# A change to a kernel

A Trainium2 kernel in Tile for eight cores. Each change is traced through the code before it is run; then its result is given, and at the end why.

## The inputs

From the reference program:

~~~python
kernel_name = 'mk_seq_preln_d1_jaxref_r8_ccb9d7'
~~~

The reference program's inputs, by name, type and shape, before any split over the cores:

~~~text
L0_attn_x: bfloat16 [4, 256, 256]
L0_attn_wq: bfloat16 [2048, 256]
L0_attn_wk: bfloat16 [512, 256]
L0_attn_wv: bfloat16 [512, 256]
L0_attn_wo: bfloat16 [256, 2048]
L0_ffn_W1: bfloat16 [1024, 256]
L0_ffn_W2: bfloat16 [256, 1024]
L0_ffn_W3: bfloat16 [1024, 256]
~~~

## The kernel

This version passes the check below.

~~~python
import itertools
import numpy as np
import ml_dtypes
import concourse.bass as bass
from concourse import mybir
BF = mybir.dt.bfloat16
F32 = mybir.dt.float32
AF = mybir.ActivationFunctionType
ALU = mybir.AluOpType
def input_shard_spec():
    g = ("core_b", "hbm")
    every = ("core_a", "core_b", "hbm")
    return {
        "L0_attn_x": ("core_a", None, None),
        "L0_attn_wq": (g, None),
        "L0_attn_wk": (g, None),
        "L0_attn_wv": (g, None),
        "L0_attn_wo": (None, g),
        "L0_ffn_W1": (every, None),
        "L0_ffn_W2": (every, None),
        "L0_ffn_W3": (every, None),
    }
def _hadamard(n):
    h = np.ones((1, 1), np.float32)
    while h.shape[0] < n:
        h = np.block([[h, h], [h, -h]])
    return h
def _constants():
    bf = ml_dtypes.bfloat16
    c = {}
    pos = np.arange(256, dtype=np.float64)
    inv = 1.0 / 10000.0 ** (np.arange(0, 128, 2, dtype=np.float64) / 128)
    ang = np.concatenate([inv, inv])[:, None] * pos[None, :]
    c["trig"] = np.concatenate([np.cos(ang), np.sin(ang)], axis=1)
    h8 = _hadamard(8)
    mix = np.zeros((32, 4, 2, 8, 32), np.float32)
    for g in range(2):
        for al in range(4):
            for a in range(8):
                mix[:, al, g, a, :] = h8[a, 2 * al + g] * np.eye(32) / 32.0
    fold = np.zeros((128, 144), np.float32)
    for r in range(8):
        for p in range(16):
            fold[16 * r + p, 32 * (r // 4) + p + 16] = 1.0
    c["late"] = np.concatenate([mix.reshape(128, 512), _hadamard(128), fold, fold / 4.0], axis=1)
    diff = pos[None, :] - pos[:128, None]
    masks = np.zeros((8, 128, 1024), np.float64)
    for core in range(8):
        for h in range(4):
            lam = 2.0 ** (-8.0 * (4 * (core % 4) + h + 1) / 16)
            masks[core, :, 256 * h:256 * h + 256] = np.where(diff >= 0, np.exp(-lam * np.maximum(diff, 0)), 0.0)
    c["mask"] = masks
    return {k: np.ascontiguousarray(v).astype(bf) for k, v in c.items()}
def kernel(tc, ins, outs):
    nc = tc.nc
    consts = {k: nc.inline_tensor(v, name="kc_" + k) for k, v in _constants().items()}
    pid = nc.sync.partition_id()
    groups = [list(range(8))]
    x_in = ins["L0_attn_x"]
    out_rows = outs[0].rearrange("b s d -> (b s) d")
    with (
        tc.sbuf_pool(name="sb", bufs=1) as sb,
        tc.psum_pool(name="ps", bufs=1) as ps,
    ):
        def S(shape, dt, name):
            return sb.tile(shape, dt, name=name)
        ring = itertools.cycle(range(6))
        def P(shape, dt, name, bank=None):
            bank = next(ring) if bank is None else bank
            return ps.tile(shape, dt, name=name, tag=f"bank{bank}", bufs=1)
        x_sb = [S([128, 2, 256], BF, f"x_sb{b}") for b in range(2)]
        xp = [S([128, 2, 256], BF, f"xp{b}") for b in range(2)]
        part = [S([128, 2, 256], BF, f"part{b}") for b in range(2)]
        parts = [S([128, 2, 256], BF, f"parts{b}") for b in range(2)]
        fino = [S([64, 256], BF, f"fino{b}") for b in range(2)]
        fin = [S([128, 4, 256], BF, f"fin{b}") for b in range(2)]
        ident_t = S([128, 128], BF, "ident")
        ident = ident_t[:]
        trig_t = S([128, 2, 256], BF, "trig")
        trig = trig_t[:]
        late = S([128, 928], BF, "late")
        mix = late[:, 0:512].rearrange("p (g c) -> p g c", g=2)
        had = late[:, 512:640]
        fold = late[:, 640:784]
        fold4 = late[:, 784:928]
        core_t = S([128, 1024], BF, "core_t")
        mask = core_t[:].rearrange("p (h c) -> p h c", h=4)
        wq = S([128, 4, 256], BF, "wq")
        wk = S([128, 256], BF, "wk")
        wv = S([128, 256], BF, "wv")
        wo = S([128, 2, 512], BF, "wo")
        w1 = S([128, 256], BF, "w1")
        w3 = S([128, 256], BF, "w3")
        w2 = S([128, 2, 128], BF, "w2")
        agi = S([128, 512], BF, "agi")
        ag = S([128, 8, 512], BF, "ag")
        ag2 = S([128, 8, 256], BF, "ag2")
        hid = [S([128, 8, 128], BF, f"hid{b}") for b in range(2)]
        xc2 = [S([128, 256], BF, f"xc2{b}") for b in range(2)]
        dg = [S([128, 64], BF, f"dg{b}") for b in range(2)]
        agi2 = S([128, 256], BF, "agi2")
        half = S([128, 4], F32, "half")
        warm = S([128, 512], BF, "warm")
        wqT = S([128, 2, 4, 128], BF, "wqT")
        wkT = S([128, 2, 128], BF, "wkT")
        wvT = S([128, 2, 128], BF, "wvT")
        woT = S([128, 4, 256], BF, "woT")
        xnT = S([128, 2, 512], BF, "xnT")
        ET = mybir.EngineType
        with (
            tc.collective(
                replica_groups=groups, shared_outs=[t[:] for t in (ag, ag2, *xp, *parts, *fin)], sems=9
            ) as cc,
            tc.manual_schedule(engines={ET.PE, ET.Activation, ET.DVE, ET.Pool, ET.SP}),
        ):
            sems = iter(cc.sems)
            def send(dst, src, **kw):
                sem = next(sems)
                inc = cc.remote_dma_broadcast_einops(dst, src, remote_sem=sem, **kw)
                cc.wait_inc(sem, inc, acquire=[dst])
            pending = {}
            def send_piece(key, dsts, piece, src, last, **kw):
                if key not in pending:
                    pending[key] = [next(sems), 0]
                pending[key][1] += cc.remote_dma_broadcast_einops(piece, src, remote_sem=pending[key][0], **kw)
                if last:
                    cc.wait_inc(*pending[key], acquire=[d[:] for d in dsts])
            nc.vector.memset(warm[:], 0.0)
            nc.vector.memset(wk[:, 0:1], 0.0)
            nc.vector.memset(half[:], -0.5)
            nc.sync.dma_start(out=x_sb[0][:], in_=x_in[0].rearrange("(h p) d -> p h d", p=128))
            nc.scalar.dma_start(out=wk[:], in_=ins["L0_attn_wk"][:, :])
            nc.scalar.preload_act_table_set("silu_and_others")
            wq_in = ins["L0_attn_wq"].rearrange("(h e) d -> e h d", e=128)
            for hp in range(2):
                nc.sync.dma_start(out=wq[:, 2 * hp:2 * hp + 2], in_=wq_in[:, 2 * hp:2 * hp + 2])
            nc.sync.dma_start(out=x_sb[1][:], in_=x_in[1].rearrange("(h p) d -> p h d", p=128))
            nc.sync.dma_start(out=wv[:], in_=ins["L0_attn_wv"][:, :])
            for c in range(2):
                nc.sync.dma_start(out=trig_t[:, c], in_=consts["trig"][:, 256 * c:256 * c + 256])
            my_mask = consts["mask"][bass.ds(pid, 1)].rearrange("o p c -> (o p) c")
            for c in (slice(0, 512), slice(512, 1024)):
                nc.sync.dma_start(out=core_t[:, c], in_=my_mask[:, c])
            nc.gpsimd.memset(ident, 1.0)
            nc.gpsimd.affine_select(
                out=ident, in_=ident, pattern=[[-1, 128]], compare_op=ALU.is_equal, fill=0.0, base=0,
                channel_multiplier=1,
            )
            nc.gpsimd.dma_start(out=w1[:], in_=ins["L0_ffn_W1"][:, :])
            nc.gpsimd.dma_start(out=w3[:], in_=ins["L0_ffn_W3"][:, :])
            nc.gpsimd.dma_start(
                out=w2[:], in_=ins["L0_ffn_W2"].rearrange("d (a g p) -> (d a) g p", g=2, p=128)
            )
            nc.gpsimd.dma_start(out=late[:], in_=consts["late"][:, :])
            for b in range(2):
                nc.gpsimd.memset(xc2[b][64:128], 0.0)
                nc.gpsimd.memset(dg[b][64:128], 0.0)
                nc.gpsimd.memset(hid[b][:, :, 64:128], 0.0)
            for k in range(2):
                nc.sync.dma_start(out=wo[:, k], in_=ins["L0_attn_wo"][128 * k:128 * k + 128, :])
            spin_t = P([128, 512], F32, "spin", bank=6)
            def spin(n, cols=512):
                for _ in range(n):
                    nc.tensor.matmul(spin_t[:, 0:cols], warm[:, 0:128], warm[:, 0:cols], start=True, stop=True)
            mv_t = S([128, 4, 2], F32, "mv")
            ve_t, rs_t, rsq_t = [S([128, 4], F32, n) for n in ("ve", "rs", "rsq")]
            ln = []
            for b in range(2):
                two = slice(2 * b, 2 * b + 2)
                ln.append(dict(
                    st=S([128, 2, 6], F32, f"st{b}"), mv=mv_t[:, two], rs=rs_t[:, two], rs2=rsq_t[:, two],
                    xn=S([128, 2, 256], BF, f"xn{b}"), nm=S([128, 1], F32, f"nm{b}"),
                ))
            def ln1_stats(b, hs=(0, 1)):
                t = ln[b]
                for h in hs:
                    nc.vector.bn_stats(out=t["st"][:, h, :], in_=x_sb[b][:, h, :])
            def ln1_aggr(b, h):
                t = ln[b]
                nc.vector.bn_aggr(out=t["mv"][:, h, :], in_=t["st"][:, h, :])
            def ln1_mean(b):
                junk = S([128, 256], BF, f"junk{b}")
                nc.scalar.activation(
                    junk[:], x_sb[b][:, 1, :], AF.Identity, scale=-1.0 / 256, accum_out=ln[b]["nm"][:]
                )
            def ln1_scales():
                nc.gpsimd.tensor_scalar(out=ve_t[:], in0=mv_t[:, :, 1], scalar1=1e-5, scalar2=None, op0=ALU.add)
                nc.gpsimd.tensor_tensor(out=rs_t[:], in0=ve_t[:], in1=half[:], op=ALU.pow)
                nc.gpsimd.tensor_tensor(out=rsq_t[:], in0=rs_t[:], in1=rs_t[:], op=ALU.mult)
            def ln1_center(b):
                t = ln[b]
                nc.vector.tensor_scalar(
                    out=t["xn"][:, 0, :], in0=x_sb[b][:, 0, :], scalar1=t["mv"][:, 0, 0:1], scalar2=None,
                    op0=ALU.subtract,
                )
                mean, op = (t["nm"][:], ALU.add) if b == 0 else (t["mv"][:, 1, 0:1], ALU.subtract)
                nc.vector.tensor_scalar(
                    out=t["xn"][:, 1, :], in0=x_sb[b][:, 1, :], scalar1=mean, scalar2=None, op0=op
                )
            def x_transpose(b, pX):
                for h in range(2):
                    for dh in range(2):
                        nc.tensor.transpose(
                            pX[dh][:, 128 * h:128 * h + 128], ln[b]["xn"][:, h, 128 * dh:128 * dh + 128], ident
                        )
            kr = [S([128, 2, 256], BF, f"kr{b}") for b in range(2)]
            qr = [S([128, 2, 4, 256], BF, f"qr{b}") for b in range(2)]
            kk = [S([128, 2, 256], BF, f"kk{b}") for b in range(2)]
            qq = [S([128, 4, 256], BF, f"qq{b}") for b in range(2)]
            v = [S([128, 2, 128], BF, f"v{b}") for b in range(2)]
            def proj_k(b):
                pk = P([128, 256], F32, f"pk{b}")
                for dh in range(2):
                    nc.tensor.matmul(
                        pk[:], wkT[:, dh], xnT[:, dh, 256 * b:256 * b + 256], start=dh == 0, stop=dh == 1
                    )
                nc.scalar.copy(kk[b][:, 0], pk[:])
                nc.scalar.copy(kk[b][0:64, 1], pk[64:128])
                nc.scalar.mul(kk[b][64:128, 1], pk[0:64], -1.0)
            def proj_q(b, hp):
                proj_q_out(b, hp, proj_q_mm(b, hp))
            def proj_q_mm(b, hp):
                pq = P([128, 2, 256], F32, f"pq{b}{hp}")
                for u in range(2):
                    for dh in range(2):
                        nc.tensor.matmul(
                            pq[:, u], wqT[:, dh, 2 * hp + u], xnT[:, dh, 256 * b:256 * b + 256],
                            start=dh == 0, stop=dh == 1,
                        )
                return pq
            def proj_q_out(b, hp, pq):
                nc.scalar.copy(qq[b][:, 2 * hp:2 * hp + 2], pq[:])
            def proj_v(b):
                pv = P([128, 2, 128], F32, f"pv{b}")
                for jt in range(2):
                    for dh in range(2):
                        c = 256 * b + 128 * jt
                        nc.tensor.matmul(
                            pv[:, jt], xnT[:, dh, c:c + 128], wvT[:, dh], start=dh == 0, stop=dh == 1
                        )
                return pv
            def proj_v_out(b, pv):
                for jt in range(2):
                    nc.scalar.mul(v[b][:, jt], pv[:, jt], ln[b]["rs2"][:, jt:jt + 1])
            def rope_k(b):
                kc = S([128, 2, 256], BF, f"kc{b}")
                ks = S([128, 2, 256], BF, f"ks{b}")
                for n, dst in ((0, kc), (1, ks)):
                    nc.vector.tensor_tensor(
                        out=dst[:], in0=kk[b][:], in1=trig[:, n:n + 1, :].to_broadcast([128, 2, 256]), op=ALU.mult
                    )
                nc.vector.tensor_tensor(out=kr[b][:, 0], in0=kc[:, 0], in1=ks[:, 1], op=ALU.subtract)
                nc.vector.tensor_tensor(out=kr[b][:, 1], in0=kc[:, 1], in1=ks[:, 0], op=ALU.add)
            def rope_q(b, hp, n, eng):
                u = slice(2 * hp, 2 * hp + 2)
                eng.tensor_tensor(
                    out=qr[b][:, n, u], in0=qq[b][:, u], in1=trig[:, n:n + 1, :].to_broadcast([128, 2, 256]),
                    op=ALU.mult,
                )
            p0 = [S([128, 4, 256], BF, f"p0{b}") for b in range(2)]
            p1 = [S([128, 4, 128], BF, f"p1{b}") for b in range(2)]
            oT = [S([128, 4, 256], BF, f"oT{b}") for b in range(2)]
            s0 = {}
            def scores_mm(b, hp, bank=None):
                u = slice(2 * hp, 2 * hp + 2)
                s0[b, hp] = P([128, 2, 256], F32, f"s0{b}{hp}", bank=bank)
                for n in range(2):
                    nc.tensor.matmul(s0[b, hp][:], kr[b][:, n, 0:128], qr[b][:, n, u], start=n == 0, stop=n == 1)
            def scores_mask(b, hp):
                u = slice(2 * hp, 2 * hp + 2)
                nc.vector.tensor_tensor(out=p0[b][:, u], in0=s0[b, hp][:], in1=mask[:, u], op=ALU.mult)
            def scores_late(b):
                s1 = P([128, 4, 128], F32, f"s1{b}")
                for n in range(2):
                    nc.tensor.matmul(
                        s1[:], kr[b][:, n, 128:256], qr[b][:, n, :, 128:256], start=n == 0, stop=n == 1
                    )
                if b == 0:
                    s1c = S([128, 4, 128], BF, f"s1c{b}")
                    nc.scalar.copy(s1c[:], s1[:])
                    return lambda: nc.gpsimd.tensor_tensor(out=p1[b][:], in0=s1c[:], in1=mask[:, :, 0:128], op=ALU.mult)
                else:
                    nc.vector.tensor_tensor(out=p1[b][:], in0=s1[:], in1=mask[:, :, 0:128], op=ALU.mult)
            po = {}
            def values_a(b):
                for hp in range(2):
                    po[b, hp] = P([128, 2, 256], F32, f"po{b}{hp}")
                    nc.tensor.matmul(
                        po[b, hp][:], v[b][:, 0], p0[b][:, 2 * hp:2 * hp + 2], start=True, stop=False
                    )
            def values_b(b):
                for hp in range(2):
                    nc.tensor.matmul(
                        po[b, hp][:, :, 128:256], v[b][:, 1], p1[b][:, 2 * hp:2 * hp + 2], start=False, stop=True
                    )
                nc.scalar.copy(oT[b][:, 0:2], po[b, 0][:])
                nc.vector.tensor_copy(oT[b][:, 2:4], po[b, 1][:])
            def out_proj(b, t):
                py = P([128, 256], F32, f"py{b}{t}")
                for h in range(4):
                    nc.tensor.matmul(
                        py[:], oT[b][:, h, 128 * t:128 * t + 128], woT[:, h], start=h == 0, stop=h == 3
                    )
                rs = ln[b]["rs"][:, t:t + 1]
                if t == 0:
                    nc.vector.tensor_scalar(out=part[b][:, t], in0=py[:], scalar1=rs, scalar2=None, op0=ALU.mult)
                else:
                    nc.scalar.mul(part[b][:, t], py[:], rs)
            def exchange(b, t):
                send(parts[b][:, t], part[b][:, t], rearrange="R (S p) f -> S (R p) f")
            w2v = ag2[:].rearrange("p r (a d) -> p r a d", a=8)
            xcT = [S([128, 2, 64], BF, f"xcT{b}") for b in range(2)]
            xn2T = [S([128, 2, 64], BF, f"xn2T{b}") for b in range(2)]
            px = [None, None]
            gates = {}
            def fold_x(b):
                px[b] = P([128, 256], F32, f"px{b}", bank=tail["px"][b])
                for t in range(2):
                    nc.tensor.matmul(
                        px[b][:], fold4[:, 16 - 16 * t:144 - 16 * t], xp[b][:, t], start=t == 0, stop=False
                    )
            def fold_in(b):
                for t in range(2):
                    nc.tensor.matmul(
                        px[b][:], fold[:, 16 - 16 * t:144 - 16 * t], parts[b][:, t], start=False, stop=t == 1
                    )
            ln2_t = []
            for b in range(2):
                ln2_t.append((
                    S([64, 6], F32, f"st2{b}"), S([64, 2], F32, f"mv2{b}"), S([64, 1], F32, f"rv2{b}"),
                    xc2[b], dg[b],
                ))
            def ln2_stats(b):
                nc.vector.bn_stats(out=ln2_t[b][0][:], in_=px[b][0:64])
            def ln2_aggr(b):
                nc.vector.bn_aggr(out=ln2_t[b][1][:], in_=ln2_t[b][0][:])
            rs2 = [S([64, 1], F32, f"rs2{b}") for b in range(2)]
            def ln2_root(b):
                _, mv2, rv2, _, _ = ln2_t[b]
                nc.vector.tensor_scalar(out=rv2[:], in0=mv2[:, 1:2], scalar1=1e-5, scalar2=None, op0=ALU.add)
                nc.gpsimd.tensor_tensor(out=rs2[b][:], in0=rv2[:], in1=half[0:64, 0:1], op=ALU.pow)
            def ln2_center(b):
                _, mv2, _, xc2, _ = ln2_t[b]
                nc.scalar.activation(xc2[0:64], px[b][0:64], AF.Identity, bias=mv2[:, 0:1], scale=-1.0)
            def ln2_diag(b):
                nc.vector.tensor_scalar(
                    out=dg[b][0:64], in0=ident[0:64, 0:64], scalar1=rs2[b][:], scalar2=None, op0=ALU.mult
                )
            def ln2_turn(b, plain):
                xc2, dg = ln2_t[b][3:5]
                key = "pC" if plain else "pN"
                if key not in gates:
                    gates[key] = P([128, 2, 2, 64], F32, key, bank=tail[key])
                pN = gates[key][:, b]
                for dh in range(2):
                    nc.tensor.matmul(
                        pN[:, dh], xc2[:, 128 * dh:128 * dh + 128], ident[:, 0:64] if plain else dg[:],
                        start=True, stop=True,
                    )
            def ln2_turned(b, plain):
                dst, src = (xcT if plain else xn2T)[b][:], gates["pC" if plain else "pN"][:, b]
                if plain and b == 0:
                    nc.scalar.mul(dst, src, -1.0)
                else:
                    nc.vector.tensor_scalar(out=dst, in0=src, scalar1=-1.0, scalar2=None, op0=ALU.mult)
            def ffn_up(b, n, some=range(8)):
                if (b, n) not in gates:
                    gates[b, n] = P([128, 8, 64], F32, f"pg{b}{n}", bank=tail["pg"][b][n])
                src = (xn2T, xcT)[n][b]
                for a in some:
                    for dh in range(2):
                        c = 256 * n + 128 * dh
                        nc.tensor.matmul(gates[b, n][:, a], ag[:, a, c:c + 128], src[:, dh], start=dh == 0, stop=dh == 1)
            sg = [S([128, 8, 64], BF, f"sg{b}") for b in range(2)]
            def ffn_silu(b, lo, hi):
                nc.scalar.activation(sg[b][:, lo:hi], gates[b, 0][:, lo:hi], AF.Silu)
            lin = [S([128, 8, 64], BF, f"lin{b}") for b in range(2)]
            def ffn_mix(b, lo, hi):
                nc.vector.tensor_tensor(
                    out=hid[b][:, lo:hi, 0:64], in0=sg[b][:, lo:hi], in1=lin[b][:, lo:hi], op=ALU.mult
                )
            xr = [S([64, 256], F32, f"xr{b}") for b in range(2)]
            pf = {}
            def ffn_down(b, c):
                pf[b, c] = P([128, 4, 32], F32, f"pf{b}{c}", bank=tail["pf"][b][c])
                for a in range(8):
                    nc.tensor.matmul(
                        pf[b, c][:], hid[b][:, a], w2v[:, 4 * c:4 * c + 4, a, :], start=a == 0, stop=a == 7
                    )
            def ffn_out(b, c):
                cols = slice(128 * c, 128 * c + 128)
                nc.vector.scalar_tensor_tensor(
                    out=fino[b][:, cols], in0=pf[b, c][0:64].rearrange("p r d -> p (r d)"), scalar=rs2[b][:],
                    in1=xr[b][:, cols], op0=ALU.mult, op1=ALU.add,
                )
                send_piece(
                    ("fin", b), [fin[b]], fin[b][:, :, cols], fino[b][:, cols], c == 1,
                    repeat="R (t p) f -> S (R p) t f", sizes={"t": 4, "p": 16},
                )
            def store(b):
                for pair in range(2):
                    base = 512 * pair + 256 * b
                    nc.sync.dma_start(
                        out=out_rows[base:base + 256].rearrange("(h p) d -> p h d", p=128),
                        in_=fin[b][:, 2 * pair:2 * pair + 2],
                    )
            spin(5)
            ln1_mean(0)
            ln1_stats(0, [0])
            ln1_aggr(0, 0)
            ln1_center(0)
            pK = P([128, 2, 128], BF, "pK")
            pT = [P([128, 2, 2, 128], BF, f"pT{hp}") for hp in range(2)]
            def turn_wq(hp):
                for dh in range(2):
                    for u in range(2):
                        nc.tensor.transpose(
                            pT[hp][:, dh, u, :], wq[:, 2 * hp + u, 128 * dh:128 * dh + 128], ident
                        )
            turn_wq(0)
            for dh in range(2):
                nc.tensor.transpose(pK[:, dh, :], wk[:, 128 * dh:128 * dh + 128], ident)
            nc.scalar.copy(wkT[:], pK[:])
            pX = [P([128, 256], BF, f"pX0{dh}") for dh in range(2)]
            x_transpose(0, pX)
            ln1_stats(0, [1])
            ln1_stats(1, [0])
            ln1_aggr(0, 1)
            nc.scalar.copy(xnT[:, 0, 0:256], pX[0][:])
            nc.vector.tensor_copy(xnT[:, 1, 0:256], pX[1][:])
            nc.scalar.copy(wqT[:, :, 0:2], pT[0][:])
            ln1_stats(1, [1])
            turn_wq(1)
            nc.scalar.copy(wqT[:, 0, 2:4], pT[1][:, 0])
            proj_k(0)
            ln1_aggr(1, 0)
            ln1_aggr(1, 1)
            ln1_center(1)
            pq00 = proj_q_mm(0, 0)
            pX1 = P([128, 2, 256], BF, "pX1")
            x_transpose(1, [pX1[:, 0], pX1[:, 1]])
            nc.scalar.copy(xnT[:, :, 256:512], pX1[:])
            nc.vector.tensor_copy(wqT[:, 1, 2:4], pT[1][:, 1])
            pVW = P([128, 6, 128], BF, "pVW", bank=7)
            def turn_ffn(w, at):
                for dh in range(2):
                    nc.tensor.transpose(pVW[:, at + dh], w[:, 128 * dh:128 * dh + 128], ident)
            turn_ffn(wv, 0)
            proj_q_out(0, 0, pq00)
            proj_q(0, 1)
            turn_ffn(w1, 2)
            turn_ffn(w3, 4)
            proj_k(1)
            proj_q(1, 0)
            proj_q(1, 1)
            ln1_scales()
            for b in range(2):
                send_piece(
                    "x", xp, xp[b][:], x_sb[b][:], b == 1, rearrange="R (S p) t f -> S (R p) t f"
                )
            rope_k(0)
            rope_q(0, 0, 0, nc.vector)
            rope_q(0, 0, 1, nc.vector)
            rope_q(0, 1, 0, nc.vector)
            rope_q(0, 1, 1, nc.gpsimd)
            scores_mm(0, 0)
            nc.scalar.copy(wvT[:], pVW[:, 0:2])
            pO = P([128, 4, 2, 128], BF, "pO", bank=6)
            for h in range(4):
                for k in range(2):
                    nc.tensor.transpose(pO[:, h, k], wo[:, k, 128 * h:128 * h + 128], ident)
            nc.scalar.copy(agi[:], pVW[:, 2:6].rearrange("p a c -> p (a c)"))
            scores_mm(0, 1)
            rope_k(1)
            rope_q(1, 0, 0, nc.vector)
            rope_q(1, 1, 0, nc.vector)
            scores_mask(0, 0)
            rope_q(1, 0, 1, nc.gpsimd)
            late0_mask = scores_late(0)
            pv0 = proj_v(0)
            rope_q(1, 1, 1, nc.gpsimd)
            scores_mm(1, 0)
            pv1 = proj_v(1)
            send(ag[:], agi[:], repeat="R p f -> S p R f")
            late0_mask()
            proj_v_out(0, pv0)
            scores_mask(0, 1)
            scores_mm(1, 1, bank=7)
            proj_v_out(1, pv1)
            scores_mask(1, 0)
            scores_mask(1, 1)
            scores_late(1)
            values_a(0)
            nc.scalar.copy(woT[:, 0:2], pO[:, 0:2].rearrange("p h k c -> p h (k c)"))
            nc.scalar.copy(woT[:, 2:4], pO[:, 2:4].rearrange("p h k c -> p h (k c)"))
            values_b(0)
            values_a(1)
            values_b(1)
            y = [next(ring) for _ in range(6)]
            tail = dict(
                px=[y[0], y[1]], pN=y[2], pC=7, pg=[[y[3], y[4]], [y[5], 6]], pf=[[7, y[3]], [y[4], y[2]]],
            )
            out_proj(0, 0)
            exchange(0, 0)
            out_proj(0, 1)
            exchange(0, 1)
            out_proj(1, 0)
            exchange(1, 0)
            out_proj(1, 1)
            exchange(1, 1)
            fold_x(0)
            fold_in(0)
            ln2_stats(0)
            ln2_aggr(0)
            pM = P([128, 256], F32, "pM", bank=7)
            for g in range(2):
                nc.tensor.matmul(pM[:], w2[:, g], mix[:, g], start=g == 0, stop=g == 1)
            wm = S([128, 256], BF, "wm")
            nc.scalar.copy(wm[:], pM[:])
            ln2_center(0)
            ln2_root(0)
            fold_x(1)
            fold_in(1)
            ln2_stats(1)
            pH = P([128, 256], F32, "pH", bank=6)
            nc.tensor.matmul(pH[:], had, wm[:], start=True, stop=True)
            nc.scalar.copy(agi2[:], pH[:])
            send(ag2[:], agi2[:], repeat="R p f -> S p R f")
            ln2_turn(0, True)
            ln2_turned(0, True)
            ln2_diag(0)
            ln2_aggr(1)
            ln2_turn(0, False)
            ln2_root(1)
            ln2_center(1)
            ln2_turned(0, False)
            nc.scalar.copy(xr[0][:], px[0][0:64])
            ffn_up(0, 1)
            ln2_turn(1, True)
            nc.scalar.copy(lin[0][:], gates[0, 1][:])
            ffn_up(0, 0)
            ln2_diag(1)
            ln2_turned(1, True)
            ln2_turn(1, False)
            ln2_turned(1, False)
            for lo in (0, 4):
                ffn_silu(0, lo, lo + 4)
                ffn_mix(0, lo, lo + 4)
            ffn_up(1, 1)
            nc.scalar.copy(lin[1][:], gates[1, 1][:])
            ffn_up(1, 0)
            ffn_silu(1, 0, 4)
            ffn_silu(1, 4, 8)
            nc.scalar.copy(xr[1][:], px[1][0:64])
            ffn_down(0, 0)
            ffn_mix(1, 0, 4)
            ffn_mix(1, 4, 8)
            ffn_out(0, 0)
            ffn_down(0, 1)
            ffn_out(0, 1)
            store(0)
            for c in range(2):
                ffn_down(1, c)
                ffn_out(1, c)
            store(1)
~~~

## The check

Each version is built for the chip and then run in the instruction-level simulator with its race detector on. The run must end, and the outputs must be finite and agree with the reference within bounds. A version can fail by a data race, a semaphore race, a deadlock, NaN or inf, wrong values, a read of memory that it has not written, or a refusal by the build. The simulator fills memory that was never written with NaN and refuses most reads of bytes that still belong to an earlier tile. Tile gives a tile its slot at its first write; tiles of one tag take their slots in the order in which the code first writes them, while other ready work may be reordered; a deadlock over slots is found when the kernel is built.

## Change 1, to the kernel above

~~~diff
--- before.py
+++ after.py
@@ -99,6 +99,7 @@
         xc2 = [S([128, 256], BF, f"xc2{b}") for b in range(2)]
         dg = [S([128, 64], BF, f"dg{b}") for b in range(2)]
         agi2 = S([128, 256], BF, "agi2")
+        turned = S([128, 128], BF, "turned")
         half = S([128, 4], F32, "half")
         warm = S([128, 512], BF, "warm")
         wqT = S([128, 2, 4, 128], BF, "wqT")
@@ -152,6 +153,7 @@
                 out=w2[:], in_=ins["L0_ffn_W2"].rearrange("d (a g p) -> (d a) g p", g=2, p=128)
             )
             nc.gpsimd.dma_start(out=late[:], in_=consts["late"][:, :])
+            nc.gpsimd.memset(turned[:, 64:128], 0.0)
             for b in range(2):
                 nc.gpsimd.memset(xc2[b][64:128], 0.0)
                 nc.gpsimd.memset(dg[b][64:128], 0.0)
@@ -363,17 +365,22 @@
                     nc.scalar.mul(dst, src, -1.0)
                 else:
                     nc.vector.tensor_scalar(out=dst, in0=src, scalar1=-1.0, scalar2=None, op0=ALU.mult)
-            def ffn_up(b, n, some=range(8)):
-                if (b, n) not in gates:
-                    gates[b, n] = P([128, 8, 64], F32, f"pg{b}{n}", bank=tail["pg"][b][n])
+            def ffn_up(b, n):
                 src = (xn2T, xcT)[n][b]
-                for a in some:
+                for a in range(8):
+                    lo = a if n else a % 4
+                    if lo == 0:
+                        banks = tail["pg"][b][n]
+                        width = 8 if n else 4
+                        pg = gates[b, n, a // width] = P(
+                            [128, width, 64], F32, f"pg{b}{n}{a}", bank=banks[a // width]
+                        )
                     for dh in range(2):
                         c = 256 * n + 128 * dh
-                        nc.tensor.matmul(gates[b, n][:, a], ag[:, a, c:c + 128], src[:, dh], start=dh == 0, stop=dh == 1)
+                        nc.tensor.matmul(pg[:, lo], ag[:, a, c:c + 128], src[:, dh], start=dh == 0, stop=dh == 1)
             sg = [S([128, 8, 64], BF, f"sg{b}") for b in range(2)]
             def ffn_silu(b, lo, hi):
-                nc.scalar.activation(sg[b][:, lo:hi], gates[b, 0][:, lo:hi], AF.Silu)
+                nc.scalar.activation(sg[b][:, lo:hi], gates[b, 0, lo // 4][:], AF.Silu)
             lin = [S([128, 8, 64], BF, f"lin{b}") for b in range(2)]
             def ffn_mix(b, lo, hi):
                 nc.vector.tensor_tensor(
@@ -381,12 +388,23 @@
                 )
             xr = [S([64, 256], F32, f"xr{b}") for b in range(2)]
             pf = {}
-            def ffn_down(b, c):
+            def ffn_down(b, c, some=range(8)):
+                if (b, c) not in pf:
+                    pf[b, c] = P([128, 4, 32], F32, f"pf{b}{c}", bank=tail["pf"][b][c])
+                for a in some:
+                    nc.tensor.matmul(
+                        pf[b, c][:], hid[b][:, a], w2v[:, 4 * c:4 * c + 4, a, :], start=a == 0, stop=a == 7
+                    )
+            def ffn_down_turned(b, c):
+                pt = P([128, 64], F32, f"pt{b}{c}", bank=tail["pt"])
+                for a in range(8):
+                    nc.tensor.matmul(
+                        pt[:], w2v[:, 4 * c:4 * c + 4, a, :], hid[b][:, a, 0:64], start=a == 0, stop=a == 7
+                    )
+                nc.scalar.copy(turned[:, 0:64], pt[:])
+            def ffn_turn_back(b, c):
                 pf[b, c] = P([128, 4, 32], F32, f"pf{b}{c}", bank=tail["pf"][b][c])
-                for a in range(8):
-                    nc.tensor.matmul(
-                        pf[b, c][:], hid[b][:, a], w2v[:, 4 * c:4 * c + 4, a, :], start=a == 0, stop=a == 7
-                    )
+                nc.tensor.matmul(pf[b, c][:], turned[:], ident, start=True, stop=True)
             def ffn_out(b, c):
                 cols = slice(128 * c, 128 * c + 128)
                 nc.vector.scalar_tensor_tensor(
@@ -498,7 +516,7 @@
             values_b(1)
             y = [next(ring) for _ in range(6)]
             tail = dict(
-                px=[y[0], y[1]], pN=y[2], pC=7, pg=[[y[3], y[4]], [y[5], 6]], pf=[[7, y[3]], [y[4], y[2]]],
+                px=[y[0], y[1]], pN=y[2], pC=7, pg=[[[y[3], 6], [y[4]]], [[y[5], y[2]], [6]]], pf=[[7, y[5]], [y[4], 6]], pt=y[3],
             )
             out_proj(0, 0)
             exchange(0, 0)
@@ -537,7 +555,7 @@
             nc.scalar.copy(xr[0][:], px[0][0:64])
             ffn_up(0, 1)
             ln2_turn(1, True)
-            nc.scalar.copy(lin[0][:], gates[0, 1][:])
+            nc.scalar.copy(lin[0][:], gates[0, 1, 0][:])
             ffn_up(0, 0)
             ln2_diag(1)
             ln2_turned(1, True)
@@ -547,7 +565,8 @@
                 ffn_silu(0, lo, lo + 4)
                 ffn_mix(0, lo, lo + 4)
             ffn_up(1, 1)
-            nc.scalar.copy(lin[1][:], gates[1, 1][:])
+            nc.scalar.copy(lin[1][:, 0:4], gates[1, 1, 0][:, 0:4])
+            nc.vector.tensor_copy(lin[1][:, 4:8], gates[1, 1, 0][:, 4:8])
             ffn_up(1, 0)
             ffn_silu(1, 0, 4)
             ffn_silu(1, 4, 8)
@@ -556,10 +575,13 @@
             ffn_mix(1, 0, 4)
             ffn_mix(1, 4, 8)
             ffn_out(0, 0)
-            ffn_down(0, 1)
+            ffn_down_turned(0, 1)
+            ffn_down(1, 0, range(6))
+            ffn_turn_back(0, 1)
             ffn_out(0, 1)
+            ffn_down(1, 0, range(6, 8))
+            ffn_out(1, 0)
             store(0)
-            for c in range(2):
-                ffn_down(1, c)
-                ffn_out(1, c)
+            ffn_down(1, 1)
+            ffn_out(1, 1)
             store(1)
~~~

### Trace

1. Diff, hunk by hunk.
 - Adds `turned` [128,128] bf16 in SBUF, 256 B per partition.
 - Adds a Pool memset of `turned[:, 64:128]`.
 - `ffn_up` loses `some`. For n=0 it makes two [128,4,64] tiles, for n=1 one [128,8,64] tile. `gates` keys become (b, n, half), and `ffn_silu` reads the half tile.
 - `ffn_down` gains `some`. `ffn_down_turned`, using `tail["pt"]`, and `ffn_turn_back` are new.
 - `tail` banks: pg00=[y3,6], pg01=[y4], pg10=[y5,y2], pg11=[6], pf=[[7,y5],[y4,6]], pt=y3.
 - `lin[0]` reads the new key. `lin[1]` is split between ACT and DVE.
 - The end order becomes turned(0,1), down(1,0) a=0..5, turn back, out(0,1), down a=6..7, out(1,0), store(0), down/out(1,1), store(1).

2. `turned`: who writes it? Pool writes columns 64..127, and `nc.scalar.copy(turned[:, 0:64], pt[:])` writes 0..63. The only reader is `ffn_turn_back`, called once, after both. All 128 columns and 128 partitions are covered. It is written once, so no reuse hazard exists. Growth of 256 B is small. Tile orders the Pool write, the ACT write and the PE read.

3. `ffn_up(b, 0)` by hand.
 - a=0: lo=0, width 4, `banks[0]`, tile pg{b}00.
 - a=3: lo=3, same tile.
 - a=4: lo=0, `banks[4 // 4]` = `banks[1]`, tile pg{b}04.
 - a=7: lo=3.

 For n=1, lo=a, so only a=0 allocates, from `banks[0]`, width 8: 8*64*4 = 2048 B, exactly one bank. Names pg000, pg004, pg010, pg100, pg104 and pg110 are distinct. Each a finishes its dh=0, dh=1 pair before the next `start`, so a later clearing of the bank's bits hits only complete sums.

4. `ffn_silu(b, 4, 8)` reads `gates[b, 0, 1][:]`, [128,4,64], into `sg[b][:, 4:8]`, the same shape. `ffn_silu(b, 0, 4)` uses key 0. `lin[0]` reads `gates[0, 1, 0]`, full width 8. No old two-part key for gates remains, and `pC`/`pN` are string keys.

5. Bank succession: does any new first write on PE need a release that can only come later? PE is in program order.
 - y4: an earlier ring tile, pg010 (freed by the `lin[0]` copy), then pf10. The copy precedes and depends only on `ffn_up(0,1)`.
 - y3: py11, pg000 (freed by silu(0,0,4)), then pt01.
 - Bank 6: pH (freed by the `agi2` copy), pg004 (freed by silu(0,4,8)), pg110 (freed by both `lin[1]` copies), then pf11.
 - y2: py10, pN, then pg104. `pN` has two readers, `ln2_turned(0, False)` and `ln2_turned(1, False)`, both before `ffn_up(1, 0)`, whose `xn2T[1]` needs the second anyway.
 - y5: an earlier ring tile, pg100 (freed by silu(1,0,4)), then pf01.
 - Bank 7: pM, pC, then pf00. The last pC reader is `ln2_turned(1, True)`.

 No displaced tile is touched after its successor's first write.

6. Cross-engine cycle?
 - ACT: silu(0,0,4), silu(0,4,8), `lin[1]` low half, silu(1,*), `xr[1]`, copy to `turned`.
 - DVE: turned(1,False), mix(0,*), `lin[1]` high half, mix(1,*), out(0,0), out(0,1), out(1,0), out(1,1).
 - PE: up(1,1), up(1,0), down(0,0), turned(0,1), down(1,0) a<6, turn back, down a=6,7, down(1,1).

 up(1,1) needs silu(0,4,8), which needs up(0,0), already past. down(1,0) needs mix(1,*), which needs silu(1,*) and both lin halves, all produced by earlier PE work. Turn back needs the ACT copy, which needs `pt`, issued earlier. Every edge points backward in the emitted order, so no cycle forms.

7. `lin[1]` halves: ACT and DVE read one PSUM bank. The Trainium skill says two engines on one bank and quadrant at once collide, reads against reads included. Both read the single tile pg110, and Tile's bank tracker serializes same-bank pairs of two engines within a tensor. `mix(1,0,4)` waits for the ACT half, `mix(1,4,8)` for the DVE half. That closes the conflict.

8. `ffn_down_turned(0, 1)`: stationary `w2v[:, 4:8, a, :]` is [128,4,32], 128 columns; moving `hid[0][:, a, 0:64]` is 64 columns; output `pt` is [128,64]. lhsT.T @ rhs gives pt[(r d), token], summed over a=0..7. Turn back: `turned` is [128 (r d), 128 token], rhs is `ident`, giving pf[token, (r d)], the same layout `ffn_down` made. Tokens 64..127 are zero and never read, since `ffn_out` takes `[0:64]`.

9. Is the strided stationary operand legal? Its partitions come from dim 0, and later dims step 256 and 1 elements inside the `ag2` row, which fits the encoding. All operands are bf16 in SBUF and the output is fp32 in PSUM. The output `pf` [128,4,32] against `ident` [128,128] has equal counts, 128, but a different number of dims. Whether the builder compares shapes or counts is not printed. This is the residual doubt.

10. Interleaved accumulation: pf10 in y4 gets a=0..5 with start only at a=0. Turn back starts in y5, a different bank, so its clearing does not reach y4's bits. Then a=6,7 add and stop. `if (b, c) not in pf` keeps the same tile on the second call. The sum over a is complete.

11. Precision: `turned` rounds the FFN sum to bf16 before scaling and residual. `fino` is bf16 already, so the added error is of one bf16 rounding, on half the columns of b=0.

12. Sends: x 1, ag 1, exchange 4, ag2 1, fin 2, total 9, equal to `sems=9`. Piece order stays (0,0),(0,1),(1,0),(1,1), and fin0 takes its semaphore before fin1. `store(0)` merely moves after the first fin1 piece. It still follows fin0's `wait_inc`, placed at `ffn_out(0, 1)`, and fin1 is another buffer. No increment or wait is added or lost.

13. Weighing: no fault follows from the printed lines. The riskiest new access is the fresh tile on a reused bank, pg104 over pN and pg110 over pg004, closed by the DVE turns and `ffn_silu(0, lo, lo + 4)` preceding them. The matmul's unequal dims and strided weights remain a small build risk. The forecast is that the version passes.

Verdict before the run: it passes the check (chance of passing: 85 in 100).

### Result

The version was refused by the build.

~~~text
AssertionError: matmul: the stationary operand (lhsT) lowers to [[2048, 128], [256, 4], [1, 32]], which must be a [K, M] pattern with exactly one free dimension (got 3 dims including the partition dim); slice or rearrange lhsT so its free dims merge (the compiler back end: "RHS AP can only have one free dimension")
~~~

## Trying a fix

The builder demands one free dimension in a stationary operand, but the reported lhsT has two: four blocks 256 elements apart, each of 32 adjacent elements. They come from `w2v[:, 4 * c:4 * c + 4, a, :]` in the new `ffn_down_turned`: `ag2` has rows of 8 * 256 = 2048 elements, one rank step is 256, and `d` has 32. The old `ffn_down` used that view only as the moving operand; exchanging the operands set off the refusal. The repair can give each `a` its 128 columns contiguously while keeping the (r d) order that the turn back expects. A local SBUF copy of ranks 4 to 7 does this without altering the exchange or the accumulation. The turn back also pairs a three-dimensional output with two-dimensional `ident`; flattening the output removes that mismatch.

~~~diff
--- before.py
+++ after.py
@@ -101,4 +101,5 @@
         agi2 = S([128, 256], BF, "agi2")
         turned = S([128, 128], BF, "turned")
+        w2c = S([128, 8, 128], BF, "w2c")
         half = S([128, 4], F32, "half")
         warm = S([128, 512], BF, "warm")
@@ -396,14 +397,19 @@
                         pf[b, c][:], hid[b][:, a], w2v[:, 4 * c:4 * c + 4, a, :], start=a == 0, stop=a == 7
                     )
+            def pack_w2(c):
+                for r in range(4):
+                    nc.gpsimd.tensor_copy(w2c[:, :, 32 * r:32 * r + 32], w2v[:, 4 * c + r])
             def ffn_down_turned(b, c):
                 pt = P([128, 64], F32, f"pt{b}{c}", bank=tail["pt"])
                 for a in range(8):
                     nc.tensor.matmul(
-                        pt[:], w2v[:, 4 * c:4 * c + 4, a, :], hid[b][:, a, 0:64], start=a == 0, stop=a == 7
+                        pt[:], w2c[:, a], hid[b][:, a, 0:64], start=a == 0, stop=a == 7
                     )
                 nc.scalar.copy(turned[:, 0:64], pt[:])
             def ffn_turn_back(b, c):
                 pf[b, c] = P([128, 4, 32], F32, f"pf{b}{c}", bank=tail["pf"][b][c])
-                nc.tensor.matmul(pf[b, c][:], turned[:], ident, start=True, stop=True)
+                nc.tensor.matmul(
+                    pf[b, c][:].rearrange("p r d -> p (r d)"), turned[:], ident, start=True, stop=True
+                )
             def ffn_out(b, c):
                 cols = slice(128 * c, 128 * c + 128)
@@ -551,4 +557,5 @@
             ln2_turn(0, False)
             ln2_root(1)
+            pack_w2(1)
             ln2_center(1)
             ln2_turned(0, False)
~~~

Each `w2c[:, a]` is 128 adjacent bf16 columns, so the stationary operand has one free dimension. The four Pool copies cover all of `w2c` and read `ag2` after its acquired arrival. They follow the `ag2` send in program order, so no waiting cycle across cores arises. SBUF grows by 2048 B per partition. The build may have hidden a later fault in bank reuse or interleaving, but the recounted order shows none. Chance of passing: 87 in 100.

The patched version passed the check.

The run confirms that the build accepts `w2c[:, a]` as the stationary operand and that the four Pool copies are ordered; the patched version was not run on a chip. The patch cures the fault and keeps the turned product. It gives up 2048 B per partition and puts four copies on Pool, and the turned product now waits for them. The need of the flattened `pf` output is not proven.

## Why change 1 failed

The deciding rule comes from the message: lhsT must be a [K, M] pattern with exactly one free dimension. The two free dims of the slice would merge only if the rank step equalled the length of a block, and it does not. Before the change the same slice stood in `ffn_down` as the moving operand, with `hid[b][:, a]` stationary. That place protected it, since the build accepts two free dims there.

On a chip. The build refuses this version, so no program exists and nothing reaches a chip.

The trace in hindsight. Step 9 went wrong. It asked about the strided stationary operand, computed its free steps correctly, and called it legal because they fit "the encoding". That applied the general operand layout to the stationary place without checking a rule particular to it. The passing kernel gave a sign: every stationary operand there, such as `ag[:, a, c:c + 128]`, `oT[b][:, h, 128 * t:128 * t + 128]` and `hid[b][:, a]`, has one free dim, while slices whose free dims do not merge appear in its matmuls only as moving operands, such as `qr[b][:, n, :, 128:256]`, or as outputs, such as `po[b, hp][:, :, 128:256]`. Swapping the operands of `ffn_down` broke that pattern.

Step 9 placed its residual doubt on output `pf` [128, 4, 32] against `ident` [128, 128], which is not what the build refused. The patched version flattens that output. Step 13 named "strided weights" as a small build risk, without following it, and its forecast of a pass was wrong. Step 8's layout and step 12's count of nine semaphores hold.

To carry over. When a change swaps a matmul's stationary and moving operands, write out the new lhsT pattern and check that its free dims merge into one, because a slice accepted as the moving operand may be refused as the stationary one.
